# A change to a kernel

A Trainium2 kernel in raw Bass. Each change is traced through the code before it is run; then its result is given, and at the end why.

## The inputs

The reference program's inputs, by name, type and shape:

~~~text
L0_attn_x: float32 [2, 4096, 256]
L0_attn_ln1_w: float32 [256]
L0_attn_ln1_b: float32 [256]
L0_attn_Wqk: float32 [64, 256]
L0_attn_bqk: float32 [64]
L0_attn_Wv: float32 [512, 256]
L0_attn_bv: float32 [512]
L0_attn_Wg: float32 [512, 256]
L0_attn_bg: float32 [512]
L0_attn_Wo: float32 [256, 512]
L0_attn_bo: float32 [256]
L0_attn_ln2_w: float32 [256]
L0_attn_ln2_b: float32 [256]
L0_attn_gamma: float32 [4, 64]
L0_attn_beta: float32 [4, 64]
L0_attn_pos_emb: float32 [65]
L0_ffn_wg: float32 [32, 256]
L0_ffn_w1: float32 [32, 256, 256]
L0_ffn_w2: float32 [32, 256, 256]
L0_ffn_w3: float32 [32, 256, 256]
L0_ffn_sw1: float32 [256, 256]
L0_ffn_sw2: float32 [256, 256]
L0_ffn_sw3: float32 [256, 256]
~~~

## The kernel

This version passes the check below. Parts that the changes do not touch are left out, as marked.

~~~python
import concourse.bass as bass
from concourse import mybir
from contextlib import ExitStack
P = 128
EPS = 1e-5
def build_program(nc, x, wqk_t, wv_t, wg_t, wo_t, ln1_w, ln1_b, bqk, bg, bv, bo, ln2_w, ln2_b,
                  gamma, beta, pos_emb, rope, consts, token_ids, route_t, w1, w2, w3, sw1, sw2, sw3, out):
    F32, F32R, I32, U32, BF16 = (mybir.dt.float32, mybir.dt.float32r, mybir.dt.int32,
                                 mybir.dt.uint32, mybir.dt.bfloat16)
    ALU, ACT = mybir.AluOpType, mybir.ActivationFunctionType
    AX = mybir.AxisListType.X
    NT, D = x.shape
    NBATCH = 2
    S = NT // NBATCH
# ... lines 15 to 19 left out
    NB = S // BLK
# ... lines 21 to 49 left out
    with ctx:
# ... lines 51 to 167 left out
        bank = [ctx.enter_context(nc.psum_tensor(f"bank{i}", [P, 512], F32)) for i in range(8)]
# ... lines 169 to 173 left out
        a_sd, a_xt, a_u, a_ta, a_v, a_vb, a_kvd = (sem(n) for n in ("a_sd", "a_xt", "a_u", "a_ta", "a_v", "a_vb", "a_kvd"))
# ... lines 175 to 178 left out
        p_x, p_u, p_v, p_ta, p_tb, p_kv, p_s = (sem(n) for n in (
            "p_x", "p_u", "p_v", "p_ta", "p_tb", "p_kv", "p_s"))
# ... lines 181 to 185 left out
        d_lql, d_og, d_st1, d_st2, d_st3, d_inv, d_x2, d_lg, d_hit, d_rec = (sem(n) for n in (
            "d_lql", "d_og", "d_st1", "d_st2", "d_st3", "d_inv", "d_x2", "d_lg", "d_hit", "d_rec"))
        o_s1, o_s2, o_s3, o_inv, o_wb, o_rt, o_wt, o_fin = (sem(n) for n in (
            "o_s1", "o_s2", "o_s3", "o_inv", "o_wb", "o_rt", "o_wt", "o_fin"))
# ... lines 190 to 210 left out
        LAG = 4
        WOV = LAG + 1
# ... lines 213 to 220 left out
        def attention(eng, name, first_a, step_a, last_a, first_b, step_b, step_both, step_tail, last_b):
# ... lines 222 to 228 left out
            for m in range(WOV):
                step_both(NB + m, m)
            for m in range(WOV, NB):
# ... lines 232 to 242 left out
        def laid(g, t):
            return t >= 2 if g == 0 else not NB <= g < NB + WOV
# ... lines 245 to 425 left out
        def _(pool):
            def scatter(g, first, last):
                q = g % NRB
                if first == 0:
                    pool.wait_ge(d_rec, g + 1)
# ... lines 431 to 546 left out
        def _(act):
# ... lines 548 to 664 left out
            def scales(b, g):
                act.wait_ge(d_inv, g + b * 3)
# ... lines 667 to 673 left out
            def norm_2(g, has_prev):
                if has_prev:
                    act.wait_ge(d_x2, g)
                norm(yn, lambda t: yb[:, t, :], rs_b, nm_b, TB, a_n2)
            def norm_1(g, has_prev):
                if has_prev:
                    act.wait_ge(a_n2, g)
                norm(yb, lambda t: yo[:, t, :], rs_b, nm_b, 0, a_n1)
            def out_rows(g, has_prev):
                if has_prev:
                    act.wait_ge(a_n1, g)
                for h in range(2):
                    act.wait_ge(p_wo, g * 2 + (h + 1))
                    nc.scalar.activation(yo[:, 2 * h:2 * h + 2, :],
                                         bank[4 + h][:, :].rearrange("p (t d) -> p t d", t=2), ACT.Copy) \
                        .then_inc(a_yo, 1)
            def turn(g, bk):
                if g > 0:
                    act.wait_ge(p_lg, g)
                for k in range(KD):
                    act.wait_ge(p_xt, g * KD + (k + 1))
                    nc.scalar.activation(xft[:, k, :], bank[bk + k][:, :], ACT.Copy).then_inc(a_xft, 1)
            def expo(g):
                act.wait_ge(d_lg, g + 1)
                nc.scalar.activation(pr[:, :, :], lg[:, :, :], ACT.Exp).then_inc(a_exp, 1)
            def first_b(b):
                pass
            def step_b(g, m, on):
                b = g // NB
                gates(g, 0, on[1])
                gates(g, 1, on[1])
                if on[4]:
                    turn(g - 4, 4)
                gates(g, 2, on[1])
                gates(g, 3, on[1])
                if g == NB - 1:
                    x_out(NB, 0)
                if g == NBLK - 1:
                    e_high(0, 0, 0)
                if on[4]:
                    expo(g - 4)
                if g == NB - 1:
                    sqrt_x(NB + 2)
                if g == NB - 2:
                    sqrt_x(NB + 1)
                if g == NB - 3:
                    sqrt_x(NB)
                if on[1]:
                    roots(g, on)
                if g == NB - 1:
                    silu_u(NB, 2)
                if on[1]:
                    scales(b, g)
                if on[3]:
                    norm_3(g - 3)
                if on[2]:
                    norm_2(g - 2, on[3])
                if g == NB - 1:
                    values(NB, 0)
                if on[1]:
                    norm_1(g - 1, on[2])
                if g == NB - 1:
                    values(NB, 1)
                out_rows(g, on[1])
                if g == NB - 1:
                    values(NB, 2)
                    values(NB, 3)
                if g == NB + 1:
                    split_w(0, 0)
            def square_roots(last, n):
                act.wait_ge(last, n)
                nc.scalar.activation(sd_b[:, :], mv_b[:, :, 1], ACT.Sqrt, bias=eps[:, 0:1]).then_inc(a_root, 1)
            def step_both(g, m):
                r = g - WOV
                if m == 0:
                    x_out(g + 1, 5)
                    query_high(g, m)
                    silu_u(g + 1, 5)
                    x_out(g + 2, 5)
                    square_roots(d_st2, NB - 1)
                    sqrt_x(g + 3)
# ... lines 755 to 774 stand in the diff
                values(g, 0)
# ... lines 776 to 781 stand in the diff
                if m == 1:
                    square_roots(d_st2, NB)
                if m == 2:
                    square_roots(d_st3, NB - 1)
                if m == 3:
                    square_roots(d_st3, NB)
                sqrt_x(g + 3)
            def step_tail(g, m, on, sh):
                at_ = AFTER[m]
                for i, n in enumerate(sh):
                    shared(n)
                    if i == 0:
                        turn(g - 4, 6)
                    if on[3] and i == at_["root"]:
                        roots(g, on, True)
                    if i == at_["expo"]:
                        expo(g - 4)
                    if on[3] and i == at_["n3"]:
                        scales(1, g)
                        norm_3(g - 3)
                    if on[2] and i == at_["n2"]:
                        norm_2(g - 2, on[3])
                    if on[1] and i == at_["n1"]:
                        norm_1(g - 1, on[2])
                if m == NB + 2:
                    split_w(1, 1)
            def last_b():
                e_high(NC, 0, 0)
                plain(LAST, 3)
            attention(act, "act", first_a, step_a, last_a, first_b, step_b, step_both, step_tail, last_b)
            def weighted(c, i, first):
                buf, n = c % NXB, i * (2 * NCH) + c
                act.wait_ge(p_dn, n + (N0 + 1))
                act.wait_ge(d_sx, n + 1)
                if not (first and c < NXB):
                    act.wait_ge(st_eo[buf], (i * 2 + c // NXB) * (16 * CH))
                for t in range(CH):
                    ins = nc.scalar.activation(eo[buf][:, t, :], bank[6 + c % 2][:, t * D:(t + 1) * D], ACT.Copy,
                                               scale=sx[buf][:, t, 1:2].bitcast(F32))
                ins.then_inc(a_eo, 1)
            def pair(i, first, last):
                for c in range(2 * NCH):
                    n = i * (2 * NCH) + c + N0
                    if not (last and c == 2 * NCH - 1):
                        e_high(n + 1, (c + 1) % 2, (c + 1) % 2)
                    silu(n, c % 2, 2 + c % 2)
                    h_high(n, c % 2)
                    if c > 0:
                        weighted(c - 1, i, first)
                    elif not first:
                        weighted(2 * NCH - 1, i - 1, False)
                    if c % NCH == 2 and not (last and c >= NCH):
                        split_w(i * 2 + (c // NCH + 2), c // NCH)
            pair(0, True, False)
            for i in range(1, E // 2 - 1):
                pair(i, False, False)
            pair(E // 2 - 1, False, True)
            weighted(2 * NCH - 1, E // 2 - 1, False)
            for n in range(NF):
                q = n % 2
                act.wait_ge(d_cst, n + 1)
                nc.scalar.activation(sd_c[q][:, :], mv_c[q][:, :, 1], ACT.Sqrt, bias=eps[:, 0:1]).then_inc(a_csd, 1)
                act.wait_ge(d_crs, n + 1)
                for t in range(TB):
                    ins = nc.scalar.activation(yt[n % GC][:, t, :], yt[n % GC][:, t, :], ACT.Identity,
                                               bias=nm_c[q][:, t:t + 1], scale=rs_c[q][:, t:t + 1])
                ins.then_inc(a_cn, 1)
        @block.vector
        def _(dve):
            def stats(own_, src, st, mv, tiles, done):
                for t in range(tiles):
                    ins = nc.vector.bn_stats(st[:, t, :], src(t))
                own_.step(ins)
                own_.wait()
                nc.vector.memset(gate_cell[:, :], 0.0)
                for t in range(tiles):
                    ins = nc.vector.bn_aggr(mv[:, t, :], st[:, t, :])
                ins.then_inc(done, 1)
            def inverse(own_, sd, rs, nm, mv, done):
                own_.step(nc.vector.reciprocal(rs[:, :], sd[:, :]))
# ... lines 862 to 979 left out
            def step_a(g, m):
                if g == NB + WOV:
# ... lines 982 to 1082 left out
            def slots(g, bk, at_):
# ... lines 1084 to 1101 left out
                nc.vector.tensor_scalar(dsti[q][:, :].rearrange("p (t k) -> p t k", t=TB), top_s[:, :, 0:TOPK], -1.0, float(TOP),
                                        ALU.mult, ALU.add).then_inc(d_rec, 1)
# ... lines 1104 to 1140 left out
            def scales(b, g):
                dve.wait_ge(a_root, g + b * 3)
                inverse(Own(dve, o_inv, g + (b * 3 - 1)), sd_b, rs_b, nm_b, mv_b, d_inv)
            def step_b(g, m, on):
# ... lines 1145 to 1170 left out
                if on[1]:
                    scales(b, g)
# ... lines 1173 to 1191 left out
            def step_both(g, m):
                r = g - WOV
                if m == 0:
# ... lines 1195 to 1202 left out
                    scales(0, g)
# ... lines 1204 to 1229 left out
                if m < WOV - 1:
                    scales(0, g)
                x_scale(g + 3)
                weights(r)
            def step_tail(g, m, on, sh):
                routing = Own(dve, o_rt, (g - 4) * 10)
                at_ = AFTER[m]
                for i, n in enumerate(sh):
# ... lines 1238 to 1245 left out
                    if on[3] and i == at_["inv"]:
                        scales(1, g)
# ... lines 1248 to 1303 left out
        def _(pe):
# ... lines 1305 to 1344 left out
            def add_kv(g):
                m = g % NB
                if g == 0:
                    pe.wait_ge(s_dve, SET["gb"])
                for t in range(TB):
                    pe.wait_ge(a_v, g * TB + (t + 1))
                    nc.tensor.matmul(bank[7][0:QK, :], hr[g % 2][:, t, 3, :], vt[g % 2][:, t, :], start=(m == 0 and t == 0),
                                     stop=(m == NB - 1 and t == TB - 1), skip_group_check=True).then_inc(p_kv, 1)
# ... lines 1353 to 1389 left out
            def step_a(g, m):
                if g == NB + WOV:
# ... lines 1392 to 1394 left out
                if m > 0:
                    add_kv(g - 1)
                if g == NB + WOV:
# ... lines 1398 to 1403 left out
            def last_a(b):
                add_kv(b * NB + (NB - 1))
# ... lines 1406 to 1486 left out
                pe.wait_ge(a_n3, g + 1)
                for k in range(KD):
                    for t in range(TB):
                        ins = nc.tensor.transpose(bank[bk + k][:, t * P:(t + 1) * P],
                                                  rowb[g % NRB][:, t, k * P:(k + 1) * P], ident)
                    ins.then_inc(p_xt, 1)
            def logits(g, bk, at_):
                pe.wait_ge(a_xft, g * KD + KD)
                if g > 0:
                    pe.wait_ge(d_lg, g)
                for t in range(TB):
                    for k in range(KD):
                        ins = nc.tensor.matmul(bank[bk][:, at_ + t * E:at_ + (t + 1) * E], xft[:, k, t * P:(t + 1) * P], wr[:, k, :],
                                               start=(k == 0), stop=(k == KD - 1))
                ins.then_inc(p_lg, 1)
            def wo_(g, h, has_prev):
                pe.wait_ge(d_og, g * KH + KH)
                if has_prev:
                    pe.wait_ge(a_yo, g * 2)
                nc.tensor.matmul(bank[4 + h][:, :], ones_r[:, :], ob_r[:, :, :].rearrange("p t d -> p (t d)"), start=True, stop=False,
                                 skip_group_check=True)
                for t in (2 * h, 2 * h + 1):
                    for k in range(KH):
                        ins = nc.tensor.matmul(bank[4 + h][:, (t % 2) * D:(t % 2 + 1) * D], og[:, k, t * P:(t + 1) * P], wo[:, k, :],
                                               start=False, stop=(t % 2 == 1 and k == KH - 1), skip_group_check=True)
                ins.then_inc(p_wo, 1)
            def count(g, bk, at_):
                pe.wait_ge(d_hit, g + 1)
                if g > 0:
                    pe.wait_ge(d_rec, g)
                for t in range(TB):
                    dst_ = bank[bk][:, at_ + t * E:at_ + (t + 1) * E]
                    nc.tensor.matmul(dst_, ones_b[:, :], hit_was[:, :], start=True, stop=False)
                    for s in range(t):
                        nc.tensor.matmul(dst_, ones_b[:, :], hit[:, s, :], start=False, stop=False)
                    ins = nc.tensor.matmul(dst_, tri[:, :], hit[:, t, :], start=False, stop=True)
                if g == NBLK - 1:
                    dst_ = bank[bk][:, at_ + TB * E:at_ + (TB + 1) * E]
                    nc.tensor.matmul(dst_, ones_b[:, :], hit_was[:, :], start=True, stop=False)
                    for t in range(TB):
                        ins = nc.tensor.matmul(dst_, ones_b[:, :], hit[:, t, :], start=False, stop=(t == TB - 1))
                ins.then_inc(p_cs, 1)
            def first_b(b):
                pass
            def step_b(g, m, on):
                if m == 0:
                    gate(g, 0, False)
                gate(g, 1, on[1])
                blend(g, 0, on[1])
                blend(g, 1, on[1])
                if on[4]:
                    pe.wait_ge(a_yo, g * 2)
                    turn_xf(g - 4, 4)
                gate(g, 2, on[1])
                blend(g, 2, on[1])
                if on[4]:
                    logits(g - 4, 6, 0)
                gate(g, 3, on[1])
                blend(g, 3, on[1])
                if m < NB - 1:
                    gate(g + 1, 0, True)
                if g == NBLK - 1:
                    pe.wait_ge(a_gs, NBLK * KH)
                    turn_e(0, 0, xs[0], lambda: shared_in(0))
                if g == NB - 1:
                    pe.wait_ge(a_gs, NB * KH)
                    turn_x(NB, 0)
                wo_(g, 0, on[1])
                if g == NB - 1:
                    queries(NB, 2)
                wo_(g, 1, on[1])
                if g == NB - 1:
                    values(NB, 0)
                if on[4]:
                    count(g - 4, 7, 0)
            def step_both(g, m):
                r = g - WOV
                if m == 0:
                    pe.wait_ge(a_yo, NB * 2)
                    pe.wait_ge(d_lg, NB - 4)
# ... lines 1567 to 1577 stand in the diff
                if m == 1:
                    turn_xf(r, 0)
                    queries(g + 1, 5)
                    logits(r, 6, 0)
                    values(g, m, 0, 2)
                    turn_heads(g, m)
                    values(g, m, 2, TB)
                else:
                    queries(g + 1, 5)
                    turn_xf(r, 0)
                    turn_heads(g, m)
                    logits(r, 6, 0)
                    values(g, m)
                score_products(g)
            def step_tail(g, m, on, sh):
                for i, n in enumerate(sh):
                    shared(n)
                    if i == 0:
                        pe.wait_ge(d_lg, g - 4)
                        pe.wait_ge(d_rec, g - 4)
                        turn_xf(g - 4, 6)
                    if i == 1:
                        logits(g - 4, 6, 0)
                    if i == AFTER[m]["count"]:
                        count(g - 4, 7, 0)
            def last_b():
                turn_g(0, 0)
                down(LAST, LAST % 2, 0, 3, lambda: pe.wait_ge(a_eo, LAST))
            attention(pe, "pe", first_a, step_a, last_a, first_b, step_b, step_both, step_tail, last_b)
            def pair(i, first, last):
                for c in range(2 * NCH):
                    n = i * (2 * NCH) + c + N0
                    if not (last and c == 2 * NCH - 1):
                        turn_g(c + 1, i)
                    if c % NCH == 0:
                        pe.wait_ge(d_wl, i * 2 + (c // NCH + 2))
                    if first and c == 0:
                        pe.wait_ge(d_hf, N0)
                    if first and c == 1:
                        pe.wait_ge(a_eo, N0)
                        pe.wait_ge(d_fill, 1)
                    up(n, c % 2, 1 - c // NCH, (2 + c % 2, 4 + c % 2), False)
                    if first and c == 0:
                        continue
                    m = c - 1
                    was = 0 if c == 0 else 1 - m // NCH
                    down(n - 1, m % 2, was, 6 + m % 2, lambda: pe.wait_ge(a_eo, n - 2))
            pair(0, True, False)
            for i in range(1, E // 2 - 1):
                pair(i, False, False)
            pair(E // 2 - 1, False, True)
            down(N0 + E * NCH - 1, 1, 0, 7, lambda: pe.wait_ge(a_eo, N0 + E * NCH - 2))
_OUT = (2, 4096, 256)
def kernel(L0_attn_x, L0_attn_ln1_w, L0_attn_ln1_b, L0_attn_Wqk, L0_attn_bqk, L0_attn_Wv, L0_attn_bv, L0_attn_Wg,
           L0_attn_bg, L0_attn_Wo, L0_attn_bo, L0_attn_ln2_w, L0_attn_ln2_b, L0_attn_gamma, L0_attn_beta,
           L0_attn_pos_emb, L0_ffn_wg, L0_ffn_w1, L0_ffn_w2, L0_ffn_w3, L0_ffn_sw1, L0_ffn_sw2, L0_ffn_sw3):
    import numpy as np
    import concourse.bacc as bacc
    from concourse import mybir
    from concourse.bass_utils import run_bass_kernel_spmd
    def rows(a):
        return np.ascontiguousarray(a)
    def columns(a):
        return rows(np.asarray(a).reshape(-1, 128).T)
    n, half = 4096, 32
    inv_freq = np.power(np.float32(10000.0), -(np.arange(half, dtype=np.float32) / np.float32(half)))
    angle = np.arange(n, dtype=np.float32)[:, None] * inv_freq[None, :]
    rope = np.stack([np.cos(angle), np.sin(angle)]).reshape(2, n // 128, 128, half).transpose(0, 2, 1, 3)
    p = np.arange(128)
    ident = np.eye(128, dtype=np.float32)
    before = (p[:, None] < p[None, :]).astype(np.float32)
    off_block = np.where(p[:, None] // 64 == p[None, :] // 64, 0.0, -1e30).astype(np.float32)
    slot_top = np.broadcast_to(262144 - 1280 * np.arange(32, dtype=np.float32), (128, 32))
    e = np.arange(32)
    run_first = 10.0 * p[:, None]
    run_top = 262144 - (128 * e[None, :] + p[:, None])
    edge_row = p[:, None] % 16
    edge_e = 8 * np.arange(4)[None, :] + p[:, None] // 16
    edge_top = 262144 - 1280 * edge_e - edge_row
    edge_of = (e[None, None, :] == edge_e[:, :, None]).reshape(128, 128)
# ... lines 1658 to 1680 left out
~~~

## The check

Each version is built for the chip and then run in the instruction-level simulator with its race detector on. The run must end, and the outputs must be finite and agree with the reference within bounds. A version can fail by a data race, a semaphore race, a deadlock, NaN or inf, wrong values, a read of memory that it has not written, or a refusal by the build. The simulator fills memory that was never written with NaN and refuses most reads of bytes that still belong to an earlier tile.

## Change 1, to the kernel above

~~~diff
--- before.py
+++ after.py
@@ -755,20 +755,20 @@
                     return
                 if m > 1:
                     x_out(g + 1, 5)
-                if m < WOV:
+                if m < 3:
+                    turn(r, 0)
+                if m != 2:
                     scales(0, g - 1)
                 if m == 1:
                     norm_3(NB - 3)
                     norm_2(NB - 2, True)
-                if m == 2:
-                    norm_2(NB - 1, True)
+                    norm_1(NB - 1, True)
                 if m == 3:
                     norm_3(NB - 2)
                 if m == 4:
                     norm_3(NB - 1)
-                turn(r, 0)
-                if m == 1:
-                    norm_1(NB - 1, True)
+                if m >= 3:
+                    turn(r, 0)
                 silu_u(g + 1, 5)
                 if m > 1:
                     query_high(g, m)
@@ -776,6 +776,9 @@
                 values(g, 1)
                 if m == 1:
                     query_high(g, m)
+                if m == 2:
+                    scales(0, g - 1)
+                    norm_2(NB - 1, True)
                 values(g, 2)
                 values(g, 3)
                 expo(r)
@@ -1567,11 +1570,14 @@
                     turn_x(g + 1, 5)
                     turn_heads(g, m)
                     queries(g + 1, 5)
+                    pe.wait_ge(d_rec, NB - 4)
+                    add_kv(g)
                     score_products(g)
                     return
                 pe.wait_ge(d_lg, r)
                 turn_x(g + 1, 5)
-                add_kv(g - 1)
+                if m > 1:
+                    add_kv(g - 1)
                 if m > 1:
                     count(r - 1, 2, TB * E)
                 pe.wait_ge(a_v, g * TB)
~~~

### Trace

1. The hunks, in diff order.
   - ACT `step_both`, prologue: `if m < WOV: scales(0, g - 1)` becomes `if m != 2`. For m < 3, `turn(r, 0)` moves ahead of it (bank 0/1, `xft`, `a_xft`).
   - ACT, m == 1: `norm_1(NB - 1, True)` now follows `norm_2` directly, with `turn` ahead of all three (`yo`, `yb`, `yn`, `a_n1`, `a_n2`, `a_n3`).
   - ACT, m == 2: `norm_2(NB - 1, True)` and its `scales` move behind the `values(g, 1)` call.
   - ACT, m >= 3: `turn(r, 0)` stays after `norm_3`.
   - PE, m == 0: gains `pe.wait_ge(d_rec, NB - 4)` and `add_kv(g)` (bank 7, `hr`, `vt`, `a_v`, `p_kv`).
   - PE, m >= 1: `add_kv(g - 1)` now runs only for m > 1.

2. Coverage of `add_kv`. `LAG = 4` gives `WOV = 5`, so m runs 0 to 4 with g = NB to NB+4. Before, m = 1..4 issued NB..NB+3. After, m = 0 issues NB, m = 1 issues none, and m = 2, 3, 4 issue NB+1, NB+2, NB+3. The set and order are unchanged. `start=(m == 0 and t == 0)` uses the inner `m = g % NB`, so it still fires only for g = NB, t = 0. `p_kv` reaches the same counts, and only block NB's increments come earlier. No block is lost or doubled.

3. Can the early `add_kv(NB)` read `vt` before it is written? It waits `a_v >= NB*TB + (t + 1)`. ACT's `step_b` at g == NB-1 runs `values(NB, 0)` to `values(NB, 3)`, and PE's same step issues `values(NB, 0)` to feed them. Those calls precede ACT's `step_both`, and each tile is awaited separately. The `vt` read is ordered and needs nothing from the new step.

4. Can it read `hr[NB % 2][:, t, 3, :]` too early? The `a_v` wait does not name the writer of `hr`. At m == 0, `turn_heads(g, m)` for the same g precedes the new call. The body of `turn_heads` and the writer of head 3 are left out. The passing program has `last_a(b)` issue `add_kv(b * NB + (NB - 1))` right after that block's own `step_a`, without a later block's work between. That makes same-step use plausible, but `step_a`'s interior is left out too, so a small uncertainty stays.

5. Bank 7 is the sharp point. PE's `step_b` at g = NB-1 ends with `count(NB - 5, 7, 0)`. DVE then reads those counts in `slots`, whose last printed instruction increments `d_rec`. The new first matmul has `start=True`. The Trainium skill's PSUM page says such a matmul clears the written-bits of the whole bank in the quadrants it writes, and that a read by another engine in the same bank and quadrant at that moment is an error. `d_rec >= NB - 4` means records 0..NB-5 are finished, exactly the last one taken from bank 7 here. `count` uses the same semaphore, `pe.wait_ge(d_rec, g)`, to guard its reuse of a count region. So the reader is done before the clear.

6. Is bank 7 used again between m = 0 and m = 2 while the sum is open? The printed calls give 5 to `queries`, 0 to `turn_xf`, 6 to `logits` and 2 to `count(r - 1, 2, TB * E)`. `score_products(NB)` now follows `add_kv(NB)`. In the old program `score_products(NB+1)` followed the same open group, and `turn_heads` and `values` did too. Their banks are left out, but those functions already ran while that sum was live. No other printed user enters bank 7.

7. Can the new `d_rec` wait hang? DVE needs `count(NB - 5)`, which PE issued one step earlier after `d_hit`, so the producer of `p_cs` is already queued. A cycle would need DVE to wait, directly or through another engine, for something PE issues behind this wait, such as `add_kv(NB)` or `score_products(NB)`, before `slots(NB - 5)`. DVE's place for `slots` is left out. The printed DVE m == 0 part has `scales(0, g)`, waiting `a_root >= NB`; ACT issues that root in its own m == 0 step. No printed line closes a cycle.

8. ACT m = 1, g = NB+1, r = NB-4: `turn` first waits `p_lg >= NB-4` and then `p_xt`. PE's `turn_xf(NB - 4, 0)` needs `a_n3 >= NB-3`, meaning `norm_3(NB - 4)`, done in `step_b` at g = NB-1 where `on[3]` calls `norm_3(g - 3)`. PE's earlier `pe.wait_ge(a_v, g * TB)` is met by block NB's values. So `turn` needs none of the norms now behind it. Afterwards `scales(0, NB)`, `norm_3(NB-3)`, `norm_2(NB-2)` and `norm_1(NB-1)` run; the last waits `a_n2 >= NB-1`, supplied just above it.

9. ACT m = 2, g = NB+2, r = NB-3: `turn` needs `a_n3 >= NB-2`, supplied by `norm_3(NB-3)` in m = 1. PE's `count(NB - 4, 2, TB * E)` comes ahead and needs `d_hit >= NB-3`, supplied by DVE's m = 1 step. Then `values(g, 0)` and `(g, 1)` need `p_v`, behind `logits(r, 6, 0)`, which needs `a_xft`, now produced before them. Could DVE wait for `a_n2 = NB` before producing something these values need? DVE's middle lines are left out. The known consumer is `square_roots(d_st3, NB)` at m = 3; the m = 2 root asks only `d_st3 >= NB-1`, fed by `norm_2(NB-2)` at m = 1.

10. Could `rs_b` and `nm_b` be overwritten before the delayed `norm_2(NB-1)`? DVE's next `scales(0, NB+2)` waits `a_root >= NB+2`. ACT issues that increment in `square_roots(d_st3, NB - 1)` at the end of m = 2, after the delayed norm. The delayed `scales(0, NB+1)` waits the same `d_inv` value as before. The single buffer stays safe.

11. m = 3 and m = 4: `scales`, `norm_3(NB-2)` or `norm_3(NB-1)`, then `turn` of that block. PE's `turn_xf(r, 0)` waits `a_n3 >= r+1`, supplied immediately ahead, so this order is as before and free of a cycle.

12. Weighing: the riskiest new access is the `start=True` matmul into bank 7 at m = 0, closed by `pe.wait_ge(d_rec, NB - 4)`. What remains possible is a cycle or an early `hr` read through DVE lines left out, a hang from the postponed `norm_2` being the likelier. The printed lines support a forecast of a pass.

Verdict before the run: it passes the check (chance of passing: 73 in 100).

### Result

The version passed the check.

## Why change 1 passed

A near version failed with a data race:

~~~text
PsumBankConflict: PSUM bank conflict (core 0): PE WRITE(bank7) and the earlier DVE READ(bank7) both use PSUM bank 7, partitions 0-31, and nothing orders them: the earlier instruction is DVE instruction #651 and engine PE is only synchronized with DVE instructions through #640.
Prior Instruction I-7995 : DVE TensorTensor wait:S[o_fin]>=16 out=[dt.float32@slot_set:[[128, 128], [1, 128]]] in=[dt.float32@slot_set:[[128, 128], [1, 128]], dt.float32@bank7_set:[[512, 128], [1, 128]]] op=AluOpType.subtract  update:S[o_fin]++1
[cut]
~~~

From that version to this one:

~~~diff
--- before.py
+++ after.py
@@ -1571,4 +1571,5 @@
                     turn_heads(g, m)
                     queries(g + 1, 5)
+                    pe.wait_ge(d_rec, NB - 4)
                     add_kv(g)
                     score_products(g)
~~~

The easiest place to break is bank 7 on PE at m == 0. `step_b` at g = NB-1 ends with `count(g - 4, 7, 0)`, which puts the counts of block NB-5 there. DVE reads them, and the moved `add_kv(g)` then writes `bank[7][0:QK, :]` with `start` true at t = 0. The PSUM skill page gives the rule: two engines in the same bank and quadrant must be ordered, whatever the address.

The line that orders them is `pe.wait_ge(d_rec, NB - 4)`. `slots` ends its printed part with `.then_inc(d_rec, 1)`, so NB-4 increments mean the records of blocks 0 to NB-5 are done.

The near version lacks only this line. Its message names a PE write to bank 7 and the earlier DVE instruction #651, a subtract reading 128 columns of bank 7, with PE synchronized only through #640. The writer is likely the first `add_kv(NB)` matmul and the reader likely the bank-7 read of block NB-5's counts; the message prints neither block. The `a_v` waits inside `add_kv` order ACT's `vt` writes and did not cover that read.

In the kernel before the change `add_kv(NB)` came a step later, behind `pe.wait_ge(d_lg, r)` and `turn_x(g + 1, 5)`; whether a wait inside `turn_x` covered the read is left out.

The trace in hindsight. Step 5 decided it: it names bank 7, the clear by `start=True`, the count of block NB-5 and the wait `d_rec >= NB - 4`, and the near version's message bears out that hazard. The recount agrees: `add_kv` covers NB to NB+3 over m = 0 to 4, and the root count reaches NB+2 at the end of m = 2.

Steps 4, 6, 7 and 9 rested in part on left-out lines: the writer of `hr`, the banks of `turn_heads` and `score_products`, and DVE's order. Step 5 also relied on the unprinted reader in `slots`. The pass settles these doubts for the simulator: no hang through the new wait or the delayed `norm_2`, and no early `hr` read. A run on a chip: not run.

To carry over. When an accumulation is moved earlier into a PSUM bank that another engine still drains, find the last reader of that bank and check that a wait on PE reaches the completion of that block's read; waits on the matmul's own operands may not cover it.
